# Buffering of the expert-weight broadcast tiles in the mixture-of-experts stage, and the loop order of the step that scales the hidden activations

A Trainium2 kernel in Tile, reviewed for correctness before it was run.

## The reference

~~~python
import numpy as np
import jax
import jax.numpy as jnp
def _softmax(x, axis=-1):
    return jax.nn.softmax(x, axis=axis)
def _gelu(x):
    return jax.nn.gelu(x, approximate=True)
def _silu(x):
    return jax.nn.silu(x)
def _sigmoid(x):
    return jax.nn.sigmoid(x)
def _layernorm(x, axis=-1, eps=1e-05):
    m = jnp.mean(x, axis=axis, keepdims=True)
    v = jnp.var(x, axis=axis, keepdims=True)
    return (x - m) / jnp.sqrt(v + eps)
def _scatter_add(tgt, idx, src, axis=0):
    return tgt.at[idx].add(src)
def _segment_sum(src, seg, n):
    return jax.ops.segment_sum(src, seg, n)
kernel_name = 'mk_hybrid_d1_jaxref_r8_fd0317'
def setup_inputs(seed: int=0):
    np.random.seed(seed)
    _w = jnp.asarray
    def _L0_attn_a_setup():
        import jax, jax.numpy as jnp
        import numpy as np
        HIDDEN = 512
        NH = 32
        NKV = 8
        HD = 128
        GS = 128
        BASE = 10000.0
        B, S = (2, 256)
        def _dequant(codes, scales):
            w = codes.astype(jnp.float32) - 8.0
            return w * jnp.repeat(scales, GS, axis=0)
        def _rope(x):
            s, d = (x.shape[2], x.shape[3])
            pos = jnp.arange(s, dtype=jnp.float32)
            inv_freq = 1.0 / BASE ** (jnp.arange(0, d, 2, dtype=jnp.float32) / d)
            f = pos[:, None] * inv_freq[None, :]
            cos = jnp.cos(f)[None, None]
            sin = jnp.sin(f)[None, None]
            xe = x[..., ::2]
            xo = x[..., 1::2]
            re = xe * cos - xo * sin
            ro = xo * cos + xe * sin
            return jnp.stack([re, ro], axis=-1).reshape(x.shape)
        key = jax.random.key(seed)
        ks = jax.random.split(key, 9)
        def codes(k, i, o):
            return jax.random.randint(k, (i, o), 0, 16, dtype=jnp.int32)
        def scales(k, i, o):
            return jax.random.uniform(k, (i // GS, o), dtype=jnp.float32) * 0.02
        return {'hidden_states': jax.random.normal(ks[0], (B, S, HIDDEN), jnp.float32), 'q_codes': codes(ks[1], HIDDEN, NH * HD), 'q_scales': scales(ks[2], HIDDEN, NH * HD), 'k_codes': codes(ks[3], HIDDEN, NKV * HD), 'k_scales': scales(ks[4], HIDDEN, NKV * HD), 'v_codes': codes(ks[5], HIDDEN, NKV * HD), 'v_scales': scales(ks[6], HIDDEN, NKV * HD), 'o_codes': codes(ks[7], NH * HD, HIDDEN), 'o_scales': scales(ks[8], NH * HD, HIDDEN)}
    _L0_attn_a_in = _L0_attn_a_setup()
    def _L0_attn_b_setup():
        import math
        import jax, jax.numpy as jnp
        import numpy as np
        D_MODEL = 512
        N_HEADS = 32
        N_KV_HEADS = 8
        D_HEAD = D_MODEL // N_HEADS
        GROUP = N_HEADS // N_KV_HEADS
        ROPE = dict(rope_theta=500000.0, factor=32.0, hi_freq_factor=4.0, lo_freq_factor=1.0, original_context_length=1024)
        def _rope_cos_sin(head_dim, pos, dtype):
            idx = jnp.arange(0, head_dim, 2, dtype=jnp.float32) / head_dim
            freq = 1.0 / (2.0 * math.pi) * ROPE['rope_theta'] ** (-idx)
            factor, lo, hi = (ROPE['factor'], ROPE['lo_freq_factor'], ROPE['hi_freq_factor'])
            L0 = ROPE['original_context_length']
            freq_low, freq_high = (lo / L0, hi / L0)
            freq_scaled = jnp.where(freq < freq_low, freq / factor, freq)
            smooth = jnp.clip((L0 * freq - lo) / (hi - lo), 0.0, 1.0)
            freq_smooth = (1.0 - smooth) * (freq / factor) + smooth * freq
            is_mid = (freq >= freq_low) & (freq <= freq_high)
            freq = jnp.where(is_mid, freq_smooth, freq_scaled)
            phase = 2.0 * math.pi * pos.astype(jnp.float32)[:, None] * freq[None, :]
            emb = jnp.concatenate([phase, phase], axis=-1)
            return (jnp.cos(emb).astype(dtype), jnp.sin(emb).astype(dtype))
        def _rotate_half(x):
            h = x.shape[-1] // 2
            return jnp.concatenate([-x[..., h:], x[..., :h]], axis=-1)
        key = jax.random.key(seed)
        ks = jax.random.split(key, 5)
        B, T = (1, 256)
        s = 0.02
        return {'resid': jax.random.normal(ks[0], (B, T, D_MODEL), jnp.float32), 'Wq': jax.random.normal(ks[1], (D_MODEL, D_MODEL), jnp.float32) * s, 'Wk': jax.random.normal(ks[2], (D_MODEL, N_KV_HEADS * D_HEAD), jnp.float32) * s, 'Wv': jax.random.normal(ks[3], (D_MODEL, N_KV_HEADS * D_HEAD), jnp.float32) * s, 'Wo': jax.random.normal(ks[4], (D_MODEL, D_MODEL), jnp.float32) * s}
    _L0_attn_b_in = _L0_attn_b_setup()
    def _L0_ffn_setup():
        import jax, jax.numpy as jnp
        import numpy as np
        N_EXPERTS = 8
        TOP_K = 2
        D_MODEL = 512
        RANK = 64
        key = jax.random.key(seed)
        k0, k1, k2, k3 = jax.random.split(key, 4)
        inputs = jax.random.normal(k0, (4, 256, D_MODEL), dtype=jnp.float32)
        gate_w = jax.random.normal(k1, (N_EXPERTS, D_MODEL), dtype=jnp.float32) * 0.02
        lora_A = jax.random.normal(k2, (N_EXPERTS, RANK, D_MODEL), dtype=jnp.float32) * 0.02
        lora_B = jax.random.normal(k3, (N_EXPERTS, D_MODEL, RANK), dtype=jnp.float32) * 0.02
        return {'inputs': inputs, 'gate_w': gate_w, 'lora_A': lora_A, 'lora_B': lora_B}
    _L0_ffn_in = _L0_ffn_setup()
    _d = {'L0_attn_a_hidden_states': _L0_attn_a_in['hidden_states'], 'L0_attn_a_q_codes': _L0_attn_a_in['q_codes'], 'L0_attn_a_q_scales': _L0_attn_a_in['q_scales'], 'L0_attn_a_k_codes': _L0_attn_a_in['k_codes'], 'L0_attn_a_k_scales': _L0_attn_a_in['k_scales'], 'L0_attn_a_v_codes': _L0_attn_a_in['v_codes'], 'L0_attn_a_v_scales': _L0_attn_a_in['v_scales'], 'L0_attn_a_o_codes': _L0_attn_a_in['o_codes'], 'L0_attn_a_o_scales': _L0_attn_a_in['o_scales'], 'L0_attn_b_Wq': _L0_attn_b_in['Wq'], 'L0_attn_b_Wk': _L0_attn_b_in['Wk'], 'L0_attn_b_Wv': _L0_attn_b_in['Wv'], 'L0_attn_b_Wo': _L0_attn_b_in['Wo'], 'L0_ffn_gate_w': _L0_ffn_in['gate_w'], 'L0_ffn_lora_A': _L0_ffn_in['lora_A'], 'L0_ffn_lora_B': _L0_ffn_in['lora_B']}
    _x0 = _d['L0_attn_a_hidden_states']
    _d['L0_attn_a_hidden_states'] = jax.random.normal(jax.random.fold_in(jax.random.key(seed), 1), (2, 512, 512), dtype=_x0.dtype)
    del _x0
    return _d
def reference(L0_attn_a_hidden_states, L0_attn_a_q_codes, L0_attn_a_q_scales, L0_attn_a_k_codes, L0_attn_a_k_scales, L0_attn_a_v_codes, L0_attn_a_v_scales, L0_attn_a_o_codes, L0_attn_a_o_scales, L0_attn_b_Wq, L0_attn_b_Wk, L0_attn_b_Wv, L0_attn_b_Wo, L0_ffn_gate_w, L0_ffn_lora_A, L0_ffn_lora_B):
    def _L0_attn_a_ref(hidden_states, q_codes, q_scales, k_codes, k_scales, v_codes, v_scales, o_codes, o_scales):
        import jax, jax.numpy as jnp
        import numpy as np
        HIDDEN = 512
        NH = 32
        NKV = 8
        HD = 128
        GS = 128
        BASE = 10000.0
        B, S = (2, 256)
        def _dequant(codes, scales):
            w = codes.astype(jnp.float32) - 8.0
            return w * jnp.repeat(scales, GS, axis=0)
        def _rope(x):
            s, d = (x.shape[2], x.shape[3])
            pos = jnp.arange(s, dtype=jnp.float32)
            inv_freq = 1.0 / BASE ** (jnp.arange(0, d, 2, dtype=jnp.float32) / d)
            f = pos[:, None] * inv_freq[None, :]
            cos = jnp.cos(f)[None, None]
            sin = jnp.sin(f)[None, None]
            xe = x[..., ::2]
            xo = x[..., 1::2]
            re = xe * cos - xo * sin
            ro = xo * cos + xe * sin
            return jnp.stack([re, ro], axis=-1).reshape(x.shape)
        b, s, _ = hidden_states.shape
        q = hidden_states @ _dequant(q_codes, q_scales)
        k = hidden_states @ _dequant(k_codes, k_scales)
        v = hidden_states @ _dequant(v_codes, v_scales)
        q = q.reshape(b, s, NH, HD).transpose(0, 2, 1, 3)
        k = k.reshape(b, s, NKV, HD).transpose(0, 2, 1, 3)
        v = v.reshape(b, s, NKV, HD).transpose(0, 2, 1, 3)
        q = _rope(q)
        k = _rope(k)
        rf = NH // NKV
        k = jnp.repeat(k, rf, axis=1)
        v = jnp.repeat(v, rf, axis=1)
        scale = HD ** (-0.5)
        causal = jnp.tril(jnp.ones((s, s), dtype=bool))
        mask = jnp.where(causal, 0.0, -jnp.inf).astype(q.dtype)
        scores = jnp.einsum('bhqd,bhkd->bhqk', q, k) * scale + mask[None, None]
        attn = jax.nn.softmax(scores, axis=-1)
        out = jnp.einsum('bhqk,bhkd->bhqd', attn, v)
        out = out.transpose(0, 2, 1, 3).reshape(b, s, NH * HD)
        return out @ _dequant(o_codes, o_scales)
    def _L0_attn_b_ref(resid, Wq, Wk, Wv, Wo):
        import math
        import jax, jax.numpy as jnp
        import numpy as np
        D_MODEL = 512
        N_HEADS = 32
        N_KV_HEADS = 8
        D_HEAD = D_MODEL // N_HEADS
        GROUP = N_HEADS // N_KV_HEADS
        ROPE = dict(rope_theta=500000.0, factor=32.0, hi_freq_factor=4.0, lo_freq_factor=1.0, original_context_length=1024)
        def _rope_cos_sin(head_dim, pos, dtype):
            idx = jnp.arange(0, head_dim, 2, dtype=jnp.float32) / head_dim
            freq = 1.0 / (2.0 * math.pi) * ROPE['rope_theta'] ** (-idx)
            factor, lo, hi = (ROPE['factor'], ROPE['lo_freq_factor'], ROPE['hi_freq_factor'])
            L0 = ROPE['original_context_length']
            freq_low, freq_high = (lo / L0, hi / L0)
            freq_scaled = jnp.where(freq < freq_low, freq / factor, freq)
            smooth = jnp.clip((L0 * freq - lo) / (hi - lo), 0.0, 1.0)
            freq_smooth = (1.0 - smooth) * (freq / factor) + smooth * freq
            is_mid = (freq >= freq_low) & (freq <= freq_high)
            freq = jnp.where(is_mid, freq_smooth, freq_scaled)
            phase = 2.0 * math.pi * pos.astype(jnp.float32)[:, None] * freq[None, :]
            emb = jnp.concatenate([phase, phase], axis=-1)
            return (jnp.cos(emb).astype(dtype), jnp.sin(emb).astype(dtype))
        def _rotate_half(x):
            h = x.shape[-1] // 2
            return jnp.concatenate([-x[..., h:], x[..., :h]], axis=-1)
        B, T, _ = resid.shape
        q = (resid @ Wq).reshape(B, T, N_HEADS, D_HEAD).transpose(0, 2, 1, 3)
        k = (resid @ Wk).reshape(B, T, N_KV_HEADS, D_HEAD).transpose(0, 2, 1, 3)
        v = (resid @ Wv).reshape(B, T, N_KV_HEADS, D_HEAD).transpose(0, 2, 1, 3)
        cos, sin = _rope_cos_sin(D_HEAD, jnp.arange(T), resid.dtype)
        cos = cos[None, None]
        sin = sin[None, None]
        q = q * cos + _rotate_half(q) * sin
        k = k * cos + _rotate_half(k) * sin
        qg = q.reshape(B, N_KV_HEADS, GROUP, T, D_HEAD)
        att = jnp.einsum('bhgqd,bhkd->bhgqk', qg.astype(jnp.float32), k.astype(jnp.float32)) / math.sqrt(D_HEAD)
        causal = jnp.tril(jnp.ones((T, T), dtype=bool))
        att = jnp.where(causal[None, None, None], att, -jnp.inf)
        probs = jax.nn.softmax(att, axis=-1).astype(resid.dtype)
        ctx = jnp.einsum('bhgqk,bhkd->bhgqd', probs, v)
        out = ctx.reshape(B, N_HEADS, T, D_HEAD).transpose(0, 2, 1, 3).reshape(B, T, D_MODEL)
        return out @ Wo
    def _L0_ffn_ref(inputs, gate_w, lora_A, lora_B):
        import jax, jax.numpy as jnp
        import numpy as np
        N_EXPERTS = 8
        TOP_K = 2
        D_MODEL = 512
        RANK = 64
        x = inputs.reshape(-1, inputs.shape[-1])
        T = x.shape[0]
        gate_probs = jax.nn.softmax(x @ gate_w.T, axis=-1)
        weights, sel = jax.lax.top_k(gate_probs, TOP_K)
        weights = weights / jnp.sum(weights, axis=-1, keepdims=True)
        w_full = jnp.zeros((T, N_EXPERTS), dtype=x.dtype).at[jnp.arange(T)[:, None], sel].add(weights)
        out = jnp.zeros((T, D_MODEL), dtype=x.dtype)
        for e in range(N_EXPERTS):
            y = x @ lora_A[e].T @ lora_B[e].T
            out = out + w_full[:, e:e + 1] * y
        return out.reshape(inputs.shape[:-1] + (D_MODEL,))
    x = L0_attn_a_hidden_states
    x = x + _L0_attn_a_ref(_layernorm(x, axis=-1), L0_attn_a_q_codes, L0_attn_a_q_scales, L0_attn_a_k_codes, L0_attn_a_k_scales, L0_attn_a_v_codes, L0_attn_a_v_scales, L0_attn_a_o_codes, L0_attn_a_o_scales)
    x = x + _L0_ffn_ref(_layernorm(x, axis=-1), L0_ffn_gate_w, L0_ffn_lora_A, L0_ffn_lora_B)
    x = x + _L0_attn_b_ref(_layernorm(x, axis=-1), L0_attn_b_Wq, L0_attn_b_Wk, L0_attn_b_Wv, L0_attn_b_Wo)
    x = x + _L0_ffn_ref(_layernorm(x, axis=-1), L0_ffn_gate_w, L0_ffn_lora_A, L0_ffn_lora_B)
    return x
_drawn_inputs = setup_inputs
def setup_inputs(seed=0):
    import zlib
    import numpy as np
    out = dict(_drawn_inputs(seed))
    spreads = {}
    factors = {'L0_attn_b_Wq': 8.0, 'L0_attn_b_Wk': 8.0}
    for name, (base, spread) in spreads.items():
        noise = np.random.default_rng([zlib.crc32(name.encode()), seed]).standard_normal(out[name].shape)
        drawn = base * np.exp(spread * noise) if base else spread * noise
        out[name] = jnp.asarray(drawn.astype(out[name].dtype))
    for name, factor in factors.items():
        out[name] = (out[name] * factor).astype(out[name].dtype)
    return out
~~~

## The kernel before

This version deadlocked:

~~~text
DeadlockException: Deadlock detected!
Tile rc_qb_0_0_8222 (needed by I-8224, InstTensorTensor from kernel.py::450) is waiting for a slot of tag 't' of pool 'temps' (bufs=4); all of that tag's slots are held by we_f1_1_0_8206, we_f1_1_1_8208, we_f1_1_2_8210, we_f1_1_3_8212.
Tile pkv_b_0_0_8228 (needed by I-8229, InstMatmult from kernel.py::477) is waiting for a slot of tag 'x' of pool 'ps_x' (bufs=2); all of that tag's slots are held by ph_f1_1_0_8215, pq_b_0_0_8175.
Tile hT_f1_1_8214 (needed by I-8241, InstTensorCopy from kernel.py::424) is waiting for a slot of tag 'xnT' of pool 'xnT' (bufs=2); all of that tag's slots are held by xnT_b_0_8090, xnT_f1_1_8081.
If the tiles on a line above must be live at the same time, raise bufs= for their tag or give some of them another tag.
  line 712, in kernel: with tile.TileContext(nc) as tc:
~~~

~~~python
from contextlib import ExitStack
import numpy as np
import concourse.bass as bass
import concourse.tile as tile
from concourse import mybir
from concourse.bass import ts
from concourse.masks import make_causal_mask, make_identity
from concourse._compat import with_exitstack
F32 = mybir.dt.float32
I32 = mybir.dt.int32
F32R = mybir.dt.float32r
AF = mybir.ActivationFunctionType
ALU = mybir.AluOpType
AX = mybir.AxisListType
PSUM = bass.MemoryType.PSUM
P = 128
B, S, DM = 2, 512, 512
NT = S // P
NC = DM // P
A_NH, A_NKV, A_HD = 32, 8, 128
A_G = A_NH // A_NKV
U = 512
B_NH, B_NKV, B_HD = 32, 8, 16
B_G = B_NH // B_NKV
STRIP = 32
NCH = B_NH // 4
NE, RANK = 8, 64
EPS = 1e-5
MASK = -1e30
@with_exitstack
def kernel_body(
    ctx: ExitStack,
    tc: tile.TileContext,
    x_in: bass.AP,
    q_codes: bass.AP,
    q_scales: bass.AP,
    k_codes: bass.AP,
    k_scales: bass.AP,
    v_codes: bass.AP,
    v_scales: bass.AP,
    o_codes: bass.AP,
    o_scales: bass.AP,
    wq_b: bass.AP,
    wkv_b: bass.AP,
    wo_b: bass.AP,
    gate_w: bass.AP,
    lora_a: bass.AP,
    lora_b: bass.AP,
    rope_a: bass.AP,
    rope_b: bass.AP,
    out: bass.AP,
):
    nc = tc.nc
    const = ctx.enter_context(tc.tile_pool(name="const", bufs=1))
    big = ctx.enter_context(tc.tile_pool(name="big", bufs=2))
    small = ctx.enter_context(tc.tile_pool(name="small", bufs=4))
    x = {}
    def load_x(which):
        for b in range(B):
            xb = big.tile([P, NT, DM], F32, tag="big", name=f"x_{which}_{b}")
            for t in range(NT):
                nc.sync.dma_start(xb[:, t, :], x_in[b, ts(t, P), :])
                x[b, t] = xb[:, t, :]
    load_x("a")
    ident = const.tile([P, P], F32, tag="ident", name="ident")
    make_identity(nc, ident)
    mask = const.tile([P, P], F32, tag="mask", name="mask")
    make_causal_mask(nc, mask, MASK)
    eps = const.tile([P, 1], F32, tag="eps", name="eps")
    nc.gpsimd.memset(eps, EPS)
    order = const.tile([P, NE], F32, tag="order", name="order")
    for e in range(NE):
        nc.gpsimd.memset(order[:, e : e + 1], float(NE - e))
    def norm_transposed(b, which, pool, tag, take=None):
        var = small.tile([P, NT, 2], F32, tag="mv", name=f"mv_{which}_{b}")
        for t in range(NT):
            st = small.tile([P, 6], F32, tag="st", name=f"st_{which}_{b}_{t}")
            nc.vector.bn_stats(st, x[b, t])
            nc.vector.bn_aggr(var[:, t, :], st)
        std = small.tile([P, NT], F32, tag="std", name=f"std_{which}_{b}")
        nc.scalar.activation(std, var[:, :, 1], AF.Sqrt, bias=eps)
        rstd = small.tile([P, NT], F32, tag="rstd", name=f"rstd_{which}_{b}")
        nc.vector.reciprocal(rstd, std)
        xT = None if take else xtp.tile([P, NC, S], F32, tag="xnT", name=f"xnT_{which}_{b}")
        for t in range(NT):
            xn = x[b, t] if take else lnp.tile([P, DM], F32, tag="xn", name=f"xn_{which}_{b}_{t}")
            nc.vector.tensor_scalar(
                xn, x[b, t], var[:, t, 0:1], rstd[:, t : t + 1], ALU.subtract, ALU.mult
            )
            pt = pool.tile([P, NC, P], F32, tag=tag, name=f"pxT_{which}_{b}_{t}")
            for c in range(NC):
                nc.tensor.transpose(pt[:, c, :], xn[:, ts(c, P)], ident)
            if take:
                take(t, pt)
            else:
                nc.scalar.copy(xT[:, :, ts(t, P)], pt)
        return xT
    with ExitStack() as actx:
        wpool = actx.enter_context(tc.tile_pool(name="w", bufs=4))
        wkvp = actx.enter_context(tc.tile_pool(name="wkv", bufs=2))
        xp = actx.enter_context(tc.tile_pool(name="xa", bufs=1))
        kvp = actx.enter_context(tc.tile_pool(name="kv", bufs=4))
        tabs = actx.enter_context(tc.tile_pool(name="tabs", bufs=1))
        rp = actx.enter_context(tc.tile_pool(name="rope", bufs=2))
        qtp = actx.enter_context(tc.tile_pool(name="qT", bufs=4))
        pp = actx.enter_context(tc.tile_pool(name="p", bufs=2))
        ptp = actx.enter_context(tc.tile_pool(name="pT", bufs=2))
        atp = actx.enter_context(tc.tile_pool(name="attnT", bufs=2))
        ps_mm = actx.enter_context(tc.tile_pool(name="ps_mm", bufs=2, space=PSUM))
        ps_sc = actx.enter_context(tc.tile_pool(name="ps_sc", bufs=2, space=PSUM))
        ps_tp = actx.enter_context(tc.tile_pool(name="ps_tp", bufs=2, space=PSUM))
        ps_o = actx.enter_context(tc.tile_pool(name="ps_o", bufs=2, space=PSUM))
        def own_scales(scales, rows, what):
            sc = rp.tile([P, P], F32, tag="own", name=f"rows_{what}")
            nc.sync.dma_start(sc[:rows], scales.rearrange("u (r d) -> (u r) d", d=P))
            tp = ps_tp.tile([P, P], F32, tag="tp", name=f"ps_s_{what}")
            nc.tensor.transpose(tp[:, :rows], sc[:rows], ident[:rows, :rows])
            own = tabs.tile([P, P], F32, tag=f"s{what}", name=f"s_{what}")
            nc.vector.tensor_copy(own[:, :rows], tp[:, :rows])
            return own
        def whole(codes, u, what, pool=wpool):
            cd = big.tile([P, NC * U], I32, tag="big", name=f"codes_{what}_{u}")
            nc.sync.dma_start(cd, codes[u])
            w = pool.tile([P, NC, U], F32R, tag="w", name=f"w_{what}_{u}")
            nc.scalar.activation(w.rearrange("p c n -> p (c n)"), cd, AF.Copy, bias=-8.0)
            return w
        def halves(src, hi, lo):
            nc.scalar.copy(hi, src)
            nc.vector.tensor_tensor(lo, src, hi.bitcast(F32), ALU.subtract)
        own = {
            "k": own_scales(k_scales, 2 * 4 * NC, "k"),
            "v": own_scales(v_scales, 2 * 4 * NC, "v"),
            "q": own_scales(q_scales, 8 * 4 * NC, "q"),
        }
        so = own_scales(o_scales, A_NH * NC, "o")
        tab = tabs.tile([P, 2, S], F32, tag="tab", name="tab")
        nc.sync.dma_start(tab, rope_a)
        tri = tabs.tile([P, S], F32, tag="tri", name="tri")
        nc.gpsimd.memset(tri[:, : S - P], 0.0)
        nc.gpsimd.tensor_copy(tri[:, S - P :], mask)
        xh, xl = {}, {}
        for b in range(B):
            xh[b] = xp.tile([P, NC, S], F32R, tag=f"xh{b}", name=f"xh_{b}")
            xl[b] = xp.tile([P, NC, S], F32R, tag=f"xl{b}", name=f"xl_{b}")
            norm_transposed(
                b, "a", ps_tp, "tp",
                lambda t, pt, b=b: halves(pt, xh[b][:, :, ts(t, P)], xl[b][:, :, ts(t, P)]),
            )
        acc = {b: xp.tile([P, NC, S], F32, tag=f"acc{b}", name=f"acc_{b}") for b in range(B)}
        def projected(kind, w, u, h, b, nm):
            r = rp.tile([P, S], F32, tag=f"r{kind}", name=f"r_{nm}")
            for c in range(NC):
                ps = ps_mm.tile([P, S], F32, tag="mm", name=f"ps_{nm}_{c}")
                nc.tensor.matmul(ps, w[:, c, ts(h, A_HD)], xh[b][:, c, :], start=True, stop=False)
                nc.tensor.matmul(ps, w[:, c, ts(h, A_HD)], xl[b][:, c, :], start=False, stop=True)
                n = (u * NC + c) * 4 + h
                s = own[kind][:, n : n + 1]
                if c == 0:
                    nc.scalar.activation(r, ps, AF.Copy, scale=s)
                else:
                    nc.vector.scalar_tensor_tensor(r, ps, s, r, ALU.mult, ALU.add)
                yield
            return r
        def rotated(dst, kind, w, u, h, b, nm):
            r = yield from projected(kind, w, u, h, b, nm)
            rs = rp.tile([P, S], F32, tag=f"rs{kind}", name=f"rs_{nm}")
            nc.vector.tensor_tensor(rs[0:64], r[64:128], tab[64:128, 1, :], ALU.mult)
            nc.vector.tensor_tensor(rs[64:128], r[0:64], tab[0:64, 1, :], ALU.mult)
            nc.gpsimd.tensor_tensor(r, r, tab[:, 0, :], ALU.mult)
            nc.gpsimd.tensor_tensor(dst, r, rs, ALU.add)
            yield
        def values_of(dst, w, u, h, b, nm):
            r = yield from projected("v", w, u, h, b, nm)
            tp = ps_tp.tile([P, NT, P], F32, tag="tp", name=f"tp_{nm}")
            for t in range(NT):
                nc.tensor.transpose(tp[:, t, :], r[:, ts(t, P)], ident)
            nc.scalar.copy(dst, tp)
            yield
        def softmaxed(prs, qT, kT, nm):
            for i in range(NT):
                n = (i + 1) * P
                if i % 2 == 0:
                    den = small.tile([P, 2], F32, tag="den", name=f"den_{nm}_{i}")
                sc = ps_sc.tile([P, S], F32, tag="sc", name=f"sc_{nm}_{i}")
                nc.tensor.matmul(sc[:, :n], qT[:, ts(i, P)], kT[:, :n], start=True, stop=True)
                nmx = small.tile([P, 1], F32, tag="nmx", name=f"nmx_{nm}_{i}")
                nc.vector.tensor_tensor_reduce(
                    sc[:, :n], sc[:, :n], tri[:, S - n :], -(A_HD**-0.5), 3e38,
                    ALU.add, ALU.min, nmx,
                )
                pr = pp.tile([P, n], F32, tag=f"p{i}", name=f"p_{nm}_{i}")
                nc.scalar.activation(
                    pr, sc[:, :n], AF.Exp, bias=nmx, scale=-1.0,
                    accum_out=den[:, i % 2 : i % 2 + 1],
                )
                prs.append(pr)
                if i % 2:
                    rden = small.tile([P, 2], F32, tag="rden", name=f"rden_{nm}_{i}")
                    nc.vector.reciprocal(rden, den)
                    for j in (i - 1, i):
                        nc.gpsimd.tensor_scalar(
                            prs[j], prs[j], rden[:, j % 2 : j % 2 + 1], 1.0, ALU.mult, ALU.mult
                        )
                yield
        def weighted(ah, al, prs, v, nm):
            pT = ptp.tile([P, NT, S], F32, tag="pT", name=f"pT_{nm}")
            for i in range(NT):
                tp = ps_tp.tile([P, NT, P], F32, tag="tp", name=f"tp_{nm}_{i}")
                for j in range(i + 1):
                    nc.tensor.transpose(tp[:, j, :], prs[i][:, ts(j, P)], ident)
                nc.scalar.copy(pT[:, 0 : i + 1, ts(i, P)], tp[:, 0 : i + 1, :])
                yield
            av = ps_tp.tile([P, S], F32, tag="tp", name=f"av_{nm}")
            for j in range(NT):
                nc.tensor.matmul(
                    av[:, j * P :], v[:, j, :], pT[:, j, j * P :], start=(j == 0), stop=(j == NT - 1)
                )
            halves(av, ah, al)
            yield
        def output(w, h, head, b, ah, al, nm):
            for n in range(NC):
                ps = ps_o.tile([P, S], F32, tag="o", name=f"ps_o_{nm}_{n}")
                nc.tensor.matmul(ps, w[:, h, ts(n, P)], ah, start=True, stop=False)
                nc.tensor.matmul(ps, w[:, h, ts(n, P)], al, start=False, stop=True)
                s, to = so[:, head * NC + n : head * NC + n + 1], acc[b][:, n, :]
                if head == 0:
                    nc.scalar.activation(to, ps, AF.Copy, scale=s)
                elif n == 0:
                    part = rp.tile([P, S], F32, tag="part", name=f"part_{nm}")
                    nc.scalar.activation(part, ps, AF.Copy, scale=s)
                    nc.gpsimd.tensor_tensor(to, to, part, ALU.add)
                else:
                    nc.vector.scalar_tensor_tensor(to, ps, s, to, ALU.mult, ALU.add)
                yield
        def in_turn(*stages):
            stages = list(stages)
            while stages:
                stages = [st for st in stages if next(st, stages) is not stages]
        kTs, vs, wkv = {}, {}, {}
        def keys_values(g):
            u, h = divmod(g, 4)
            if h == 0:
                wkv["k"] = whole(k_codes, u, "k", wkvp)
                wkv["v"] = whole(v_codes, u, "v", wkvp)
            for b in range(B):
                kTs[g, b] = kvp.tile([P, S], F32, tag="kT", name=f"kT_{g}_{b}")
                vs[g, b] = kvp.tile([P, NT, P], F32, tag="v", name=f"v_{g}_{b}")
                yield from rotated(kTs[g, b], "k", wkv["k"], u, h, b, f"k_{g}_{b}")
                yield from values_of(vs[g, b], wkv["v"], u, h, b, f"v_{g}_{b}")
        def some(stage, n):
            for _ in range(n):
                next(stage, None)
                yield
        in_turn(keys_values(0))
        units = [(g, b, h) for g in range(A_NKV) for b in range(B) for h in range(A_G)]
        wq, wo, qTs, prs, ats = {}, {}, {}, {}, {}
        for n in range(len(units) + 4):
            turn = []
            def at(lag):
                if 0 <= n - lag < len(units):
                    g, b, h = units[n - lag]
                    return (g, b, h, f"{g}_{b}_{h}")
            if at(3):
                g, b, h, nm = at(3)
                ats[g, b, h] = [
                    atp.tile([P, S], F32R, tag=f"a{k}", name=f"a{k}_{nm}") for k in "hl"
                ]
                turn.append(weighted(*ats[g, b, h], prs.pop((g, b, h)), vs[g, b], nm))
            if at(0):
                g, b, h, nm = at(0)
                if (b, h) == (0, 0):
                    wq[g] = whole(q_codes, g, "q")
                    wo[g] = whole(o_codes, g, "o")
                    more = keys_values(g + 1) if g + 1 < A_NKV else iter(())
                qTs[g, b, h] = qtp.tile([P, S], F32, tag="qT", name=f"qT_{nm}")
                turn.append(rotated(qTs[g, b, h], "q", wq[g], g, h, b, f"q_{nm}"))
            if at(4):
                g, b, h, nm = at(4)
                turn.append(output(wo[g], h, g * A_G + h, b, *ats.pop((g, b, h)), nm))
            if at(2):
                g, b, h, nm = at(2)
                prs[g, b, h] = []
                turn.append(softmaxed(prs[g, b, h], qTs.pop((g, b, h)), kTs[g, b], nm))
            turn.append(some(more, 3))
            in_turn(*turn)
        load_x("r")
        for b in range(B):
            for t in range(NT):
                tp = ps_tp.tile([P, NC, P], F32, tag="tp", name=f"px_{b}_{t}")
                for n in range(NC):
                    nc.tensor.transpose(tp[:, n, :], acc[b][:, n, ts(t, P)], ident)
                nc.vector.tensor_tensor(
                    x[b, t], x[b, t], tp.rearrange("p n f -> p (n f)"), ALU.add
                )
    xtp = ctx.enter_context(tc.tile_pool(name="xnT", bufs=2))
    w2 = ctx.enter_context(tc.tile_pool(name="w2", bufs=1))
    gw = w2.tile([P, NC, NE], F32, tag="gw", name="gw")
    nc.sync.dma_start(gw, gate_w)
    la = w2.tile([P, NC, NE * RANK], F32, tag="la", name="la")
    nc.sync.dma_start(la, lora_a.rearrange("(c p) n -> p c n", p=P))
    lb = w2.tile([P, NC, DM], F32, tag="lb", name="lb")
    nc.sync.dma_start(lb, lora_b.rearrange("(c p) n -> p c n", p=P))
    wq2 = w2.tile([P, NC, DM], F32, tag="wq2", name="wq2")
    nc.sync.dma_start(wq2, wq_b.rearrange("(c p) n -> p c n", p=P))
    wkv2 = w2.tile([P, NC, 256], F32, tag="wkv2", name="wkv2")
    nc.sync.dma_start(wkv2, wkv_b.rearrange("(c p) n -> p c n", p=P))
    wo2 = w2.tile([P, B_G, DM], F32, tag="wo2", name="wo2")
    for kh in range(2):
        for s in range(4):
            nc.sync.dma_start(
                wo2[s * STRIP + kh * B_HD : s * STRIP + (kh + 1) * B_HD, :, :],
                wo_b[ts(kh * 4 + s, B_G * B_HD), :].rearrange("(g d) n -> d g n", d=B_HD),
            )
    tabb = w2.tile([P, NT, 4, B_HD], F32, tag="tabb", name="tabb")
    nc.sync.dma_start(tabb, rope_b)
    tri = w2.tile([P, S], F32, tag="tri", name="tri")
    nc.gpsimd.memset(tri[:, : S - P], 0.0)
    nc.gpsimd.tensor_copy(tri[:, S - P :], mask)
    qpads = {
        (b, t): w2.tile([P, B_NH, STRIP], F32, tag=f"qpad{b}{t}", name=f"qpad_{b}_{t}")
        for b in range(B)
        for t in range(NT)
    }
    kpads = [w2.tile([P, B_NKV, STRIP], F32, tag=f"kpad{n}", name=f"kpad_{n}") for n in range(2)]
    vpads = [
        w2.tile([P, NT, 2, 4, STRIP], F32, tag=f"vpad{n}", name=f"vpad_{n}") for n in range(B)
    ]
    for pad in (*qpads.values(), *kpads, *vpads):
        nc.gpsimd.memset(pad, 0.0)
    for pad in kpads:
        nc.gpsimd.memset(pad[:, :, B_HD : B_HD + 1], -1.0)
    pick = w2.tile([P, B * NCH, 2, B * NCH], F32, tag="pick", name="pick")
    nc.gpsimd.memset(pick, 0.0)
    for n in range(B * NCH):
        nc.gpsimd.memset(pick[:, n, :, n : n + 1], 1.0)
    temps = ctx.enter_context(tc.tile_pool(name="temps", bufs=4))
    gate = ctx.enter_context(tc.tile_pool(name="gate", bufs=1))
    bp = ctx.enter_context(tc.tile_pool(name="b", bufs=1))
    qtp = ctx.enter_context(tc.tile_pool(name="qT2", bufs=4))
    ptp = ctx.enter_context(tc.tile_pool(name="pT2", bufs=16))
    ps_sc = ctx.enter_context(tc.tile_pool(name="ps_sc2", bufs=4, space=PSUM))
    ps_nd = ctx.enter_context(tc.tile_pool(name="ps_nd", bufs=1, space=PSUM))
    ps_x = ctx.enter_context(tc.tile_pool(name="ps_x", bufs=2, space=PSUM))
    def norm_parts(b, which):
        var = small.tile([P, NT, 2], F32, tag="mv", name=f"mv_{which}_{b}")
        for t in range(NT):
            st = small.tile([P, 6], F32, tag="st", name=f"st_{which}_{b}_{t}")
            nc.vector.bn_stats(st, x[b, t])
            nc.vector.bn_aggr(var[:, t, :], st)
        std = small.tile([P, NT], F32, tag="std", name=f"std_{which}_{b}")
        nc.scalar.activation(std, var[:, :, 1], AF.Sqrt, bias=eps)
        rstd = small.tile([P, NT], F32, tag="rstd", name=f"rstd_{which}_{b}")
        nc.vector.reciprocal(rstd, std)
        yield
        xT = xtp.tile([P, NC, S], F32, tag="xnT", name=f"xnT_{which}_{b}")
        for t in range(NT):
            xn = temps.tile([P, DM], F32, tag="t", name=f"xn_{which}_{b}_{t}")
            nc.vector.tensor_scalar(
                xn, x[b, t], var[:, t, 0:1], rstd[:, t : t + 1], ALU.subtract, ALU.mult
            )
            pt = ps_x.tile([P, NC, P], F32, tag="x", name=f"pxT_{which}_{b}_{t}")
            for c in range(NC):
                nc.tensor.transpose(pt[:, c, :], xn[:, ts(c, P)], ident)
            nc.scalar.copy(xT[:, :, ts(t, P)], pt)
            yield
        return xT
    def experts(b, which, store):
        xT = yield from norm_parts(b, which)
        nm = f"{which}_{b}"
        def st(tag, n=1):
            return gate.tile([P, NT, n], F32, tag=tag, name=f"{tag}_{nm}")
        def each(a):
            return a.to_broadcast([P, NT, NE])
        lg = ps_x.tile([P, NT, NE], F32, tag="x", name=f"lg_{nm}")
        for t in range(NT):
            for c in range(NC):
                nc.tensor.matmul(
                    lg[:, t, :], xT[:, c, ts(t, P)], gw[:, c, :], start=(c == 0), stop=(c == NC - 1)
                )
        mx, pr, den, rden = st("gmx"), st("gp", NE), st("gden"), st("grden")
        nc.vector.tensor_reduce(mx, lg, AX.X, ALU.max)
        nc.vector.tensor_tensor(pr, lg, each(mx), ALU.subtract)
        nc.scalar.activation(pr, pr, AF.Exp)
        nc.vector.tensor_reduce(den, pr, AX.X, ALU.add)
        nc.vector.reciprocal(rden, den)
        nc.vector.tensor_tensor(pr, pr, each(rden), ALU.mult)
        yield
        best, hot = [], []
        left = pr
        for n in range(2):
            m, key, km, oh = st(f"m{n}"), st(f"key{n}", NE), st(f"km{n}"), st(f"oh{n}", NE)
            nc.vector.tensor_reduce(m, left, AX.X, ALU.max)
            nc.vector.tensor_tensor(key, left, each(m), ALU.is_equal)
            nc.vector.tensor_tensor(
                key, key, order.unsqueeze(1).to_broadcast([P, NT, NE]), ALU.mult
            )
            nc.vector.tensor_reduce(km, key, AX.X, ALU.max)
            nc.vector.tensor_tensor(oh, key, each(km), ALU.is_equal)
            best.append(m)
            hot.append(oh)
            if n == 0:
                left = st("left", NE)
                nc.vector.scalar_tensor_tensor(left, oh, -2.0, pr, ALU.mult, ALU.add)
        tot, rtot, w = st("tot"), st("rtot"), st("gw", NE)
        nc.vector.tensor_tensor(tot, best[0], best[1], ALU.add)
        nc.vector.reciprocal(rtot, tot)
        nc.vector.tensor_tensor(w, hot[0], hot[1], ALU.add)
        nc.vector.tensor_tensor(w, w, pr, ALU.mult)
        nc.vector.tensor_tensor(w, w, each(rtot), ALU.mult)
        we = []
        for t in range(NT):
            wt = temps.tile([P, NE, RANK], F32, tag="t", name=f"we_{nm}_{t}")
            nc.gpsimd.tensor_copy(wt, w[:, t, :].unsqueeze(2).to_broadcast([P, NE, RANK]))
            we.append(wt.rearrange("p e r -> p (e r)"))
        hT = xtp.tile([P, NC, S], F32, tag="xnT", name=f"hT_{nm}")
        for er in range(NC):
            ph = ps_x.tile([P, S], F32, tag="x", name=f"ph_{nm}_{er}")
            for c in range(NC):
                nc.tensor.matmul(
                    ph, la[:, c, ts(er, P)], xT[:, c, :], start=(c == 0), stop=(c == NC - 1)
                )
                if c % 2:
                    yield
            nc.scalar.copy(hT[:, er, :], ph)
        for er in range(NC):
            tp = ps_x.tile([P, NT, P], F32, tag="x", name=f"wT_{nm}_{er}")
            for t in range(NT):
                nc.tensor.transpose(tp[:, t, :], we[t][:, ts(er, P)], ident)
            nc.vector.tensor_tensor(
                hT[:, er, :], hT[:, er, :], tp.rearrange("p t n -> p (t n)"), ALU.mult
            )
            yield
        for t in range(NT):
            py = ps_x.tile([P, DM], F32, tag="x", name=f"py_{nm}_{t}")
            for c in range(NC):
                nc.tensor.matmul(
                    py, hT[:, c, ts(t, P)], lb[:, c, :], start=(c == 0), stop=(c == NC - 1)
                )
                if c % 2:
                    yield
            nc.vector.tensor_tensor(x[b, t], x[b, t], py, ALU.add)
            if store:
                nc.sync.dma_start(out[b, ts(t, P), :], x[b, t])
    def rope_heads(pad, ps, nh, t, first, nm):
        hd = B_HD // 2
        src = ps.rearrange("p (h d) -> p h d", d=B_HD)
        rc = temps.tile([P, B_NH, B_HD], F32, tag="t", name=f"rc_{nm}")
        rs = temps.tile([P, B_NH, B_HD], F32, tag="t", name=f"rs_{nm}")
        cos, sin = tabb[:, t, first : first + 1, :], tabb[:, t, first + 1 : first + 2, :]
        nc.vector.tensor_tensor(rc[:, :nh], src, cos.to_broadcast([P, nh, B_HD]), ALU.mult)
        for to, of in ((0, hd), (hd, 0)):
            nc.vector.tensor_tensor(
                rs[:, :nh, to : to + hd],
                src[:, :, of : of + hd],
                sin[:, :, to : to + hd].to_broadcast([P, nh, hd]),
                ALU.mult,
            )
        nc.gpsimd.tensor_tensor(pad[:, :, :B_HD], rc[:, :nh], rs[:, :nh], ALU.add)
    kTs = {}
    def projections(b):
        xT = yield from norm_parts(b, "b")
        kT = kTs[b] = bp.tile([P, 2, S], F32, tag=f"kT{b}", name=f"kT_b_{b}")
        v = vpads[b]
        for t in range(NT):
            nm = f"b_{b}_{t}"
            kpad = kpads[t % 2]
            pq = ps_x.tile([P, DM], F32, tag="x", name=f"pq_{nm}")
            for c in range(NC):
                nc.tensor.matmul(
                    pq, xT[:, c, ts(t, P)], wq2[:, c, :], start=(c == 0), stop=(c == NC - 1)
                )
                if c % 2:
                    yield
            rope_heads(qpads[b, t], pq, B_NH, t, 2, f"q{nm}")
            pkv = ps_x.tile([P, DM], F32, tag="x", name=f"pkv_{nm}")
            for c in range(NC):
                nc.tensor.matmul(
                    pkv[:, :256], xT[:, c, ts(t, P)], wkv2[:, c, :], start=(c == 0), stop=(c == NC - 1)
                )
            rope_heads(kpad, pkv[:, 0:128], B_NKV, t, 0, f"k{nm}")
            for kh in range(2):
                nc.scalar.copy(
                    v[:, t, kh, :, kh * B_HD : (kh + 1) * B_HD],
                    pkv[:, 128 + kh * 64 : 192 + kh * 64].rearrange("p (s d) -> p s d", d=B_HD),
                )
            yield
            tp = ps_x.tile([P, 2, P], F32, tag="x", name=f"tpk_{nm}")
            kf = kpad.rearrange("p h d -> p (h d)")
            for c in range(2):
                nc.tensor.transpose(tp[:, c, :], kf[:, ts(c, P)], ident)
            nc.scalar.copy(kT[:, :, ts(t, P)], tp)
            yield
    def transposed(b, g, which):
        qT = qtp.tile([P, 2, S], F32, tag="qT", name=f"qT_b_{b}_{g}_{which}")
        for kh in range(2):
            tp = ps_x.tile([P, NT, P], F32, tag="x", name=f"tpq_b_{b}_{g}_{kh}_{which}")
            ch = kh * B_G + g
            for t in range(NT):
                qf = qpads[b, t].rearrange("p h d -> p (h d)")
                nc.tensor.transpose(tp[:, t, :], qf[:, ts(ch, P)], ident)
            nc.scalar.copy(qT[:, kh, :], tp.rearrange("p t q -> p (t q)"))
        return qT
    items = [(0, 0), (0, 1), (1, 0), (0, 2), (1, 1), (0, 3), (1, 2), (1, 3)]
    STEPS, LEAD, HELD = 12, 15, 2
    qTm, qTp, nums, oNs = {}, {}, {}, {}
    den = ps_nd.tile([P, S], F32, tag="den", name="den_b")
    def maxima():
        for b, g in items:
            qT, kT = qTm.pop((b, g)), kTs[b]
            for i, khs in ((3, (0,)), (3, (1,)), (2, (0,)), (2, (1,)), (1, (0, 1)), (0, (0, 1))):
                n = (i + 1) * P
                for s in range(4):
                    sc = ps_sc.tile([P, S], F32, tag="sc", name=f"sc_b_{b}_{g}_{i}_{khs[0]}_{s}")
                    for m, kh in enumerate(khs):
                        nc.tensor.matmul(
                            sc[:, m * n : (m + 1) * n],
                            qT[s * STRIP : s * STRIP + B_HD, kh, ts(i, P)],
                            kT[s * STRIP : s * STRIP + B_HD, kh, :n],
                            start=True,
                            stop=True,
                        )
                    for m, kh in enumerate(khs):
                        one = sc[:, m * n : (m + 1) * n]
                        head = (kh * B_G + g) * 4 + s
                        nc.vector.tensor_tensor_reduce(
                            one, one, tri[:, S - n :], 1.0, -3e38, ALU.add, ALU.max,
                            qpads[b, i][:, head, B_HD : B_HD + 1],
                        )
                    yield
    due = []
    def probabilities():
        for b, g in items:
            qT, kT = qTp.pop((b, g)), kTs[b]
            pTs = {}
            for j, khs in ((0, (0,)), (0, (1,)), (1, (0,)), (1, (1,)), (2, (0, 1)), (3, (0, 1))):
                n = S - j * P
                for s in (2, 3, 0, 1):
                    st = ps_sc.tile([P, S], F32, tag="sc", name=f"st_b_{b}_{g}_{j}_{khs[0]}_{s}")
                    pT = ptp.tile([P, S], F32, tag="pT", name=f"pT_b_{b}_{g}_{j}_{khs[0]}_{s}")
                    for m, kh in enumerate(khs):
                        nc.tensor.matmul(
                            st[:, m * n : (m + 1) * n],
                            kT[s * STRIP : s * STRIP + B_HD + 1, kh, ts(j, P)],
                            qT[s * STRIP : s * STRIP + B_HD + 1, kh, j * P :],
                            start=True,
                            stop=True,
                        )
                    w = n * len(khs)
                    nc.scalar.activation(pT[:, :w], st[:, :w], AF.Exp)
                    diag = pT[:, :w].rearrange("p (m n) -> p m n", n=n)[:, :, :P]
                    nc.gpsimd.affine_select(
                        diag, diag, [[0, len(khs)], [1, P]], ALU.is_ge, 0.0,
                        base=0, channel_multiplier=-1,
                    )
                    for m, kh in enumerate(khs):
                        pTs[j, kh, s] = pT[:, m * n : (m + 1) * n]
                    if s == 1:
                        for kh in khs:
                            pT4 = [pTs.pop((j, kh, r)) for r in range(4)]
                            due.append(lambda a=(b, g, j, kh, pT4): weighted_b(*a))
                            due.append(lambda a=(b, g, j, kh, pT4): summed(*a))
                    yield
    def weighted_b(b, g, j, kh, pT):
        first, last = j == kh == 0, j == NT - 1 and kh == 1
        if first:
            nums[b, g] = ps_nd.tile([P, S], F32, tag="num", name=f"num_b_{b}_{g}")
        for s in range(4):
            nc.tensor.matmul(
                nums[b, g][ts(s, STRIP), j * P :], vpads[b][:, j, kh, s, :], pT[s],
                start=first, stop=last,
            )
        if last:
            oNs[b, g] = bp.tile([P, S], F32, tag=f"oN{b}{g}", name=f"oN_b_{b}_{g}")
            nc.scalar.copy(oNs[b, g], nums.pop((b, g)))
    def summed(b, g, j, kh, pT):
        one = pick[:, b * NCH + kh * B_G + g].rearrange("p r c -> p (r c)")
        for s in range(4):
            nc.tensor.matmul(
                den[ts(s, STRIP), j * P :], one, pT[s],
                start=j == kh == 0 and (b, g) == items[0],
                stop=j == NT - 1 and kh == 1 and (b, g) == items[-1],
            )
    def output_b(b):
        rden = temps.tile([P, S], F32, tag="t", name=f"rden_b_{b}")
        nc.vector.reciprocal(rden, den)
        yield
        for g in range(B_G):
            rb = temps.tile([P, S], F32, tag="t", name=f"rb_b_{b}_{g}")
            rows = [b * NCH + kh * B_G + g for kh in range(2) for _ in range(B_HD)]
            nc.vector.stream_shuffle(rb, rden, rows)
            nc.vector.tensor_tensor(oNs[b, g], oNs[b, g], rb, ALU.mult)
            yield
        for i in range(NT):
            po = ps_x.tile([P, DM], F32, tag="x", name=f"po_{b}_{i}")
            for g in range(B_G):
                nc.tensor.matmul(
                    po, oNs[b, g][:, ts(i, P)], wo2[:, g, :], start=(g == 0), stop=(g == B_G - 1)
                )
                if g % 2:
                    yield
            nc.vector.tensor_tensor(x[b, i], x[b, i], po, ALU.add)
    def run(*stages):
        stages = list(stages)
        while stages:
            stages = [st for st in stages if next(st, stages) is not stages]
    def chain(*stages):
        for st in stages:
            yield from st
    run(experts(0, "f1", False))
    run(experts(1, "f1", False), projections(0))
    side = projections(1)
    ms, ps = maxima(), probabilities()
    total = len(items) * STEPS
    col = 0.0
    for step in range(total + LEAD):
        for lead in (0, 2):
            k, at = divmod(step + lead, STEPS)
            if at == 0 and k < len(items) and (lead or step == 0):
                qTm[items[k]] = transposed(*items[k], "m")
        k, at = divmod(step - STEPS, STEPS)
        if at == 1 and 0 <= k < len(items):
            qTp[items[k]] = transposed(*items[k], "p")
        for _ in range(2):
            if step < total:
                next(ms)
            if LEAD <= step:
                next(ps)
        col += 4 / 3
        while col >= 1:
            col -= 1
            if len(due) > HELD:
                due.pop(0)()
        if len(due) > 16:
            due.pop(0)()
        for _ in range(2):
            next(side, None)
        if step == LEAD + 6 * STEPS + 2:
            while due:
                due.pop(0)()
            run(side)
            side = chain(output_b(0), experts(0, "f2", True))
    while due:
        due.pop(0)()
    run(side, chain(output_b(1), experts(1, "f2", True)))
def _rope_a():
    f4 = np.float32
    inv = (f4(1.0) / f4(10000.0) ** (np.arange(0, A_HD, 2, dtype=f4) / f4(A_HD))).astype(f4)
    f = np.arange(S, dtype=f4)[:, None] * inv[None, :]
    cos, sin = np.cos(f.astype(np.float64)).T, np.sin(f.astype(np.float64)).T
    c, s = np.concatenate([cos, cos]), np.concatenate([sin, -sin])
    return np.ascontiguousarray(np.stack([c, s], axis=1).astype(f4))
def _rope_b():
    f4 = np.float32
    theta, factor, hi, lo, length = f4(500000.0), f4(32.0), f4(4.0), f4(1.0), f4(1024.0)
    idx = np.arange(0, B_HD, 2, dtype=f4) / f4(B_HD)
    freq = (f4(1.0 / (2.0 * np.pi)) * theta ** (-idx)).astype(f4)
    low, high = f4(1.0 / 1024.0), f4(4.0 / 1024.0)
    scaled = np.where(freq < low, freq / factor, freq)
    smooth = np.clip((length * freq - lo) / (hi - lo), f4(0.0), f4(1.0))
    mid = (f4(1.0) - smooth) * (freq / factor) + smooth * freq
    freq = np.where((freq >= low) & (freq <= high), mid, scaled).astype(f4)
    phase = (f4(2.0 * np.pi) * np.arange(S, dtype=f4))[:, None] * freq[None, :]
    cos, sin = np.cos(phase.astype(np.float64)), np.sin(phase.astype(np.float64))
    c, s = np.concatenate([cos, cos], axis=1), np.concatenate([-sin, sin], axis=1)
    scale = B_HD**-0.5
    tab = np.stack([c, s, c * scale, s * scale], axis=1).astype(f4)
    return np.ascontiguousarray(tab.reshape(NT, P, 4, B_HD).transpose(1, 0, 2, 3))
def _codes_in(codes, split):
    a = codes.reshape(NC, P, -1, U)
    if split:
        a = a.reshape(NC, P, -1, 4, A_HD // 2, 2).swapaxes(4, 5)
    return a.reshape(NC, P, -1, U).transpose(2, 1, 0, 3).reshape(-1, P, NC * U)
def _scales_in(scales, split):
    a = scales
    if split:
        a = a.reshape(NC, -1, 4, A_HD // 2, 2).swapaxes(3, 4)
    return a.reshape(NC, -1, U).transpose(1, 0, 2).reshape(-1, NC * U)
def kernel(**inputs):
    import concourse.bacc as _bacc
    from concourse.bass_utils import run_bass_kernel_spmd as _run
    a = {name: np.asarray(v) for name, v in inputs.items()}
    pa, pb, pf = "L0_attn_a_", "L0_attn_b_", "L0_ffn_"
    laid = {"x": a[pa + "hidden_states"]}
    for w in "qkv":
        laid[w + "_codes"] = _codes_in(a[f"{pa}{w}_codes"], w != "v")
        laid[w + "_scales"] = _scales_in(a[f"{pa}{w}_scales"], w != "v")
    laid["o_codes"] = (
        a[pa + "o_codes"].reshape(A_NKV, A_G, P, DM).transpose(0, 2, 1, 3).reshape(A_NKV, P, A_G * DM)
    )
    laid["o_scales"] = a[pa + "o_scales"].reshape(A_NKV, A_G * DM)
    laid["wq_b"] = (
        a[pb + "Wq"].reshape(DM, 2, 4, B_G, B_HD).transpose(0, 1, 3, 2, 4).reshape(DM, DM)
    )
    laid["wkv_b"] = np.concatenate([a[pb + "Wk"], a[pb + "Wv"]], axis=1)
    laid["wo_b"] = a[pb + "Wo"]
    laid["gate_w"] = a[pf + "gate_w"].reshape(NE, NC, P).transpose(2, 1, 0)
    laid["lora_a"] = a[pf + "lora_A"].reshape(NE * RANK, DM).T
    laid["lora_b"] = a[pf + "lora_B"].transpose(0, 2, 1).reshape(NE * RANK, DM)
    laid["rope_a"] = _rope_a()
    laid["rope_b"] = _rope_b()
    nc = _bacc.Bacc("TRN2", target_bir_lowering=False, num_devices=1)
    arrays, args = {}, []
    for name, v in laid.items():
        v = np.ascontiguousarray(v)
        arrays[f"in_{name}_dram"] = v
        args.append(
            nc.dram_tensor(
                f"in_{name}_dram", v.shape, mybir.dt.from_np(v.dtype), kind="ExternalInput"
            ).ap()
        )
    args.append(nc.dram_tensor("out_0_dram", (B, S, DM), F32, kind="ExternalOutput").ap())
    with tile.TileContext(nc) as tc:
        kernel_body(tc, *args)
    r = _run(nc, [arrays], core_ids=[0])
    return r.results[0]["out_0_dram"]
~~~

## The change

The routing weights of the expert stage are broadcast to 512 columns per token tile and transposed so that they can scale the hidden activations `hT`. All four broadcast tiles used to be held together in the shared `temps` pool, which starved the rope temporaries of the attention projections running alongside. The new version builds each broadcast tile just before its use, in its own two-slot pool `we`. It walks the scaling step by token tile, so one tile is broadcast, transposed in four blocks and multiplied into `hT[:, :, ts(t, P)]` before the next begins.

~~~diff
--- before.py
+++ after.py
@@ -333,8 +333,9 @@
     nc.gpsimd.memset(pick, 0.0)
     for n in range(B * NCH):
         nc.gpsimd.memset(pick[:, n, :, n : n + 1], 1.0)
     temps = ctx.enter_context(tc.tile_pool(name="temps", bufs=4))
+    wep = ctx.enter_context(tc.tile_pool(name="we", bufs=2))
     gate = ctx.enter_context(tc.tile_pool(name="gate", bufs=1))
     bp = ctx.enter_context(tc.tile_pool(name="b", bufs=1))
     qtp = ctx.enter_context(tc.tile_pool(name="qT2", bufs=4))
     ptp = ctx.enter_context(tc.tile_pool(name="pT2", bufs=16))
@@ -406,13 +407,8 @@
         nc.vector.reciprocal(rtot, tot)
         nc.vector.tensor_tensor(w, hot[0], hot[1], ALU.add)
         nc.vector.tensor_tensor(w, w, pr, ALU.mult)
         nc.vector.tensor_tensor(w, w, each(rtot), ALU.mult)
-        we = []
-        for t in range(NT):
-            wt = temps.tile([P, NE, RANK], F32, tag="t", name=f"we_{nm}_{t}")
-            nc.gpsimd.tensor_copy(wt, w[:, t, :].unsqueeze(2).to_broadcast([P, NE, RANK]))
-            we.append(wt.rearrange("p e r -> p (e r)"))
         hT = xtp.tile([P, NC, S], F32, tag="xnT", name=f"hT_{nm}")
         for er in range(NC):
             ph = ps_x.tile([P, S], F32, tag="x", name=f"ph_{nm}_{er}")
             for c in range(NC):
@@ -421,15 +417,16 @@
                 )
                 if c % 2:
                     yield
             nc.scalar.copy(hT[:, er, :], ph)
-        for er in range(NC):
-            tp = ps_x.tile([P, NT, P], F32, tag="x", name=f"wT_{nm}_{er}")
-            for t in range(NT):
-                nc.tensor.transpose(tp[:, t, :], we[t][:, ts(er, P)], ident)
-            nc.vector.tensor_tensor(
-                hT[:, er, :], hT[:, er, :], tp.rearrange("p t n -> p (t n)"), ALU.mult
-            )
+        for t in range(NT):
+            we = wep.tile([P, NE, RANK], F32, tag="we", name=f"we_{nm}_{t}")
+            nc.gpsimd.tensor_copy(we, w[:, t, :].unsqueeze(2).to_broadcast([P, NE, RANK]))
+            wef = we.rearrange("p e r -> p (e r)")
+            tp = ps_x.tile([P, NC, P], F32, tag="x", name=f"wT_{nm}_{t}")
+            for er in range(NC):
+                nc.tensor.transpose(tp[:, er, :], wef[:, ts(er, P)], ident)
+            nc.vector.tensor_tensor(hT[:, :, ts(t, P)], hT[:, :, ts(t, P)], tp, ALU.mult)
             yield
         for t in range(NT):
             py = ps_x.tile([P, DM], F32, tag="x", name=f"py_{nm}_{t}")
             for c in range(NC):
~~~

## The check

The check is the build for the chip, then a run in the instruction-level simulator with its race detector on. The run must end, and the outputs must be finite and agree with the reference within bounds. The ways it can end:

A. it passes
B. a data race: two accesses to the same memory (SBUF, PSUM or DRAM) that nothing orders, a PSUM bank conflict among them
C. a semaphore race: a wait that different increments can meet, or an increment or clear that is not ordered with a wait and can change what the wait sees
D. deadlock or hang: instructions wait on each other for ever, whether the build finds the cycle, the simulator stops, or the run times out
E. NaN or inf turns up in an output or on the way
F. wrong values: finite, but they differ from the reference by more than the check allows
G. a read of memory that was never written or still holds another tile's data, or an access out of bounds
H. the build refuses the kernel: no space, an operand or instruction that the hardware rules do not allow, or a check of the builder such as low-precision accumulation
I. the chip stops the program with an error

## The review, before the run

The build error had three lines, so each wait is traced again with the new code.

**Tag `t` of `temps` (4 slots).** The `we` tiles are gone from it. What remains in the interleaved run is `xn_*`, `rc_*` and `rs_*`. Each is freed by a transpose or by the gpsimd add in `rope_heads`. `rc_qb_0_0` now gets a slot, so `pq_b_0_0` can be evacuated. This line of the report is cured.

**Tag `we` (2 slots).** Each tile is written by the gpsimd copy, read by four transposes, then free. Safe taken alone.

**Tag `xnT` (2 slots, unchanged).** This place deserves the least trust. `run(experts(1, "f1", False), projections(0))` interleaves two generators that share `xtp`. Both pass `norm_parts` in rounds 1 to 5, so `xnT_f1_1` and `xnT_b_0` take both slots. `hT_f1_1` is a third tile of the tag, first written by `nc.scalar.copy(hT[:, er, :], ph)`. It needs one of these to end:
- `xnT_f1_1`, last read by the matmuls of `ph_f1_1_3`;
- `xnT_b_0`, last read by the matmuls of `pkv_b_0_3`.

**Tag `x` of `ps_x` (2 slots).** Each round runs the expert generator first, then the projection:
- round 6: `lg_f1_1`, `pq_b_0_0`
- round 7: `ph_f1_1_0`
- round 8: `pkv_b_0_0`
- round 9: `ph_f1_1_1`, then `tpk_b_0_0`
- round 10: `pq_b_0_1`
- round 11: `ph_f1_1_2`

`ph_f1_1_0` takes a slot and cannot be copied out, because `hT_f1_1` has no slot. The other slot passes from `pq_b_0_0` to `pkv_b_0_0`, which drains now that the rope temporaries have room. Next in the tag's order is `ph_f1_1_1`. Its matmuls run, but its copy also needs `hT_f1_1`.

Both PSUM slots are then held by `ph_f1_1_0` and `ph_f1_1_1`. `tpk_b_0_0` and everything after it waits. `ph_f1_1_2` and `ph_f1_1_3` cannot run, so `xnT_f1_1` stays live. `pq_b_0_1` to `pkv_b_0_3` cannot run, so `xnT_b_0` stays live. Hence `hT_f1_1` never gets a slot and the cycle closes. Reordering other ready work does not help, since tiles of a tag are first written in code order.

The edit removes the first line of the old report but leaves the `hT_f1_1` line as it was. The build should report waits for `tpk_b_0_0` on `x` and `hT_f1_1` on `xnT`. A third `xnT` slot would break this cycle.

**Other checks**
- `run(experts(0, "f1", False))` runs alone: `xnT_f1_0` and `hT_f1_0` fit two slots.
- Layout: `tp[:, er, :]` is the transpose of token tile t, expert-rank block er. It matches `hT[:, er, ts(t, P)]` in shape [128, 4, 128].
- PSUM: `tp` is 4 × 128 × 4 = 2048 bytes, one bank. Banks total 4 for `sc`, 2 for `den` and `num`, and 2 for `x`, making 8.
- The multiply has one PSUM input and one SBUF input, which the Trainium skill's PSUM page allows.
- `w` (gate tag `gw`, one slot) now lives until the last broadcast. The next `experts` call comes later, so nothing blocks there.
- SBUF: the second phase sums to about 207,000 bytes per partition including the new 4 KiB. The usable size is about 208 KiB, or 212,992 bytes, by the Trainium skill's SBUF page. It fits narrowly.
- Races and semaphores: Tile orders all these accesses by dependencies, and the change adds no manual synchronisation.
- Numerics: the same products are formed, only grouped by token tile.

A 2%, B 0.5%, C 0.5%, D 94%, E 0.5%, F 1%, G 0.5%, H 1%, I 0%.

Forecast: D

## The result

The version deadlocked.

~~~text
DeadlockException: Deadlock detected!
Tile we_f1_1_2_8327 (needed by I-8328, InstTensorCopy from kernel.py::423) is waiting for a slot of tag 'we' of pool 'we' (bufs=2); all of that tag's slots are held by we_f1_1_0_8290, we_f1_1_1_8300.
Tile hT_f1_1_8209 (needed by I-8236, InstTensorCopy from kernel.py::420) is waiting for a slot of tag 'xnT' of pool 'xnT' (bufs=2); all of that tag's slots are held by xnT_b_0_8093, xnT_f1_1_8084.
Tile tpk_b_0_0_8240 (needed by I-8241, InstMatmult from kernel.py::487) is waiting for a slot of tag 'x' of pool 'ps_x' (bufs=2); all of that tag's slots are held by ph_f1_1_0_8210, ph_f1_1_1_8237.
If the tiles on a line above must be live at the same time, raise bufs= for their tag or give some of them another tag.
  line 709, in kernel: with tile.TileContext(nc) as tc:
~~~

## The repair

A later version passed the same check. Against the failing version:

~~~diff
--- before.py
+++ after.py
@@ -338,7 +338,7 @@
     gate = ctx.enter_context(tc.tile_pool(name="gate", bufs=1))
     bp = ctx.enter_context(tc.tile_pool(name="b", bufs=1))
     qtp = ctx.enter_context(tc.tile_pool(name="qT2", bufs=4))
-    ptp = ctx.enter_context(tc.tile_pool(name="pT2", bufs=16))
+    ptp = ctx.enter_context(tc.tile_pool(name="pT2", bufs=12))
     ps_sc = ctx.enter_context(tc.tile_pool(name="ps_sc2", bufs=4, space=PSUM))
     ps_nd = ctx.enter_context(tc.tile_pool(name="ps_nd", bufs=1, space=PSUM))
     ps_x = ctx.enter_context(tc.tile_pool(name="ps_x", bufs=2, space=PSUM))
@@ -408,7 +408,7 @@
         nc.vector.tensor_tensor(w, hot[0], hot[1], ALU.add)
         nc.vector.tensor_tensor(w, w, pr, ALU.mult)
         nc.vector.tensor_tensor(w, w, each(rtot), ALU.mult)
-        hT = xtp.tile([P, NC, S], F32, tag="xnT", name=f"hT_{nm}")
+        hT = bp.tile([P, NC, S], F32, tag="hT", name=f"hT_{nm}")
         for er in range(NC):
             ph = ps_x.tile([P, S], F32, tag="x", name=f"ph_{nm}_{er}")
             for c in range(NC):
@@ -499,7 +499,7 @@
         return qT
     items = [(0, 0), (0, 1), (1, 0), (0, 2), (1, 1), (0, 3), (1, 2), (1, 3)]
     STEPS, LEAD, HELD = 12, 15, 2
-    qTm, qTp, nums, oNs = {}, {}, {}, {}
+    qTm, qTp, nums, oNs, dens = {}, {}, {}, {}, {}
     den = ps_nd.tile([P, S], F32, tag="den", name="den_b")
     def maxima():
         for b, g in items:
@@ -571,15 +571,21 @@
             nc.scalar.copy(oNs[b, g], nums.pop((b, g)))
     def summed(b, g, j, kh, pT):
         one = pick[:, b * NCH + kh * B_G + g].rearrange("p r c -> p (r c)")
+        start = j == kh == 0 and (b, g) in (items[0], items[6])
+        stop = j == NT - 1 and kh == 1 and (b, g) in (items[5], items[7])
         for s in range(4):
             nc.tensor.matmul(
-                den[ts(s, STRIP), j * P :], one, pT[s],
-                start=j == kh == 0 and (b, g) == items[0],
-                stop=j == NT - 1 and kh == 1 and (b, g) == items[-1],
+                den[ts(s, STRIP), j * P :], one, pT[s], start=start, stop=stop
             )
+        if stop:
+            dens[b] = bp.tile([P, S], F32, tag=f"dens{b}", name=f"dens_b_{b}")
+            if b == 0:
+                nc.vector.tensor_scalar_max(dens[b], den, 1e-30)
+            else:
+                nc.vector.tensor_tensor(dens[b], dens[0], den, ALU.add)
     def output_b(b):
         rden = temps.tile([P, S], F32, tag="t", name=f"rden_b_{b}")
-        nc.vector.reciprocal(rden, den)
+        nc.vector.reciprocal(rden, dens[b])
         yield
         for g in range(B_G):
             rb = temps.tile([P, S], F32, tag="t", name=f"rb_b_{b}_{g}")
~~~

## Which parts matter

Each of these was run through the same check:

- only the part of the repair at lines 341 to 341 (from `ptp = ctx.enter_context(tc.tile_pool(name="pT2", bufs=16))`) of the failing version: deadlocked, as before
- only the part of the repair at lines 411 to 411 (from `hT = xtp.tile([P, NC, S], F32, tag="xnT", name=f"hT_{nm}")`) of the failing version: was refused by the build ("ValueError: Not enough space for pool "pT2" with 32 kb per partition, max_allocated=0 in MemoryType.SB. There was 29.625 kb per partition left /   Pool allocated at kernel.py:341 /   line 710, in kernel: kernel_body(tc, *args)")
- only the part of the repair at lines 502 to 502 (from `qTm, qTp, nums, oNs = {}, {}, {}, {}`) of the failing version: deadlocked, as before
- the repair without its part at lines 341 to 341 (from `ptp = ctx.enter_context(tc.tile_pool(name="pT2", bufs=16))`) of the failing version: was refused by the build ("ValueError: Not enough space for pool "pT2" with 32 kb per partition, max_allocated=0 in MemoryType.SB. There was 25.625 kb per partition left /   Pool allocated at kernel.py:341 /   line 716, in kernel: kernel_body(tc, *args)")
- the repair without its part at lines 411 to 411 (from `hT = xtp.tile([P, NC, S], F32, tag="xnT", name=f"hT_{nm}")`) of the failing version: deadlocked, as before

## Why

**Lines at fault.** The expert stage takes `hT = xtp.tile([P, NC, S], F32, tag="xnT", name=f"hT_{nm}")` from `xtp`, which has `bufs=2`. Both generators in `run(experts(1, "f1", False), projections(0))` also hold an `xT` of that tag. The interleaving needs three slots and has two.

**Order of events.** Each round of `run` advances `experts` first, then `projections`. Rounds 1 to 5 are `norm_parts` in both, after which `xnT_f1_1` and `xnT_b_0` hold both slots. In code order, tag `x` (two slots) is then filled like this:
- round 6: `lg_f1_1`, `pq_b_0_0`
- round 7: `ph_f1_1_0`
- round 8: `pkv_b_0_0`
- round 9: the copy of `ph_f1_1_0` into `hT` (I-8236), `ph_f1_1_1`, `tpk_b_0_0` (I-8241)
- later: `pq_b_0_1` in round 10, `ph_f1_1_2` in 11, `ph_f1_1_3` in 13

I-8236 is the first write of `hT_f1_1`. It comes after the first writes of `xnT_f1_1` and `xnT_b_0` and waits for either to end. Their last readers come later in code: the matmuls of `ph_f1_1_3` and of `pkv_b_0_3`.

Those matmuls need slots of `x`, after `tpk_b_0_0`. I-8241 comes after the first writes of `ph_f1_1_0` and `ph_f1_1_1` and waits for one to be copied out. Both copies write `hT_f1_1`. The cycle closes.

The `we` line is a consequence. `we_f1_1_2` comes after `we_f1_1_0` and `we_f1_1_1` and waits for one of them to end. Their transposes write `wT` tiles, which follow `ph_f1_1_3` in tag `x`. Releasing `xnT_f1_1` needs no `we` tile. The repair keeps `bufs=2` for `we` and passes.

The change did end the old wait on tag `t`. The old report already had the `hT_f1_1` line with the same two holders, and the change left that tag alone.

**What the repair does.** `hT = bp.tile([P, NC, S], F32, tag="hT", ...)` gives `hT` its own slot. Each `ph` can then be copied out, so `x` drains. This is a real cure. The repair without this line deadlocked.

The line costs 4 × 512 × 4 bytes, or 8 KiB per partition. Alone it was refused, with 29.625 kb left for a 32 kb `pT2`. Changing `pT2` from 16 to 12 slots cuts its need to 24 kb. That line only makes room: alone it deadlocked, and the repair without it was refused.

The `dens` hunks touch no tag of the cycle. The line 502 part alone deadlocked, but as printed it covers the line of empty dicts and no more. The repair without line 411, which keeps the `dens` hunks, deadlocked too. By the code they serve another purpose. `output_b(0)` inverts all of `den` while the rows of `den` for (1, 3) are still zero. The repair closes the sum after `items[5]` and clamps it at 1e-30.

**Not settled.** The pair 341 and 411 without the `dens` hunks was not run. It should build past pool allocation (24 of 29.625 kb). Whether it would pass, or fail on the inverse of `den`, is not shown.

## On a chip

No program reaches a chip, because the build itself stops with `DeadlockException` inside `tile.TileContext`. This rests on the tool message; nothing shown runs these waits on hardware.

## The review in hindsight

The forecast was right, and so was the cause. The deciding step was "`hT_f1_1` is a third tile of the tag", followed by the round-by-round count of `ps_x`. That count put `ph_f1_1_0` and `ph_f1_1_1` in both slots with `tpk_b_0_0` next, exactly as the tool reported. Comparing with the old report's untouched `hT_f1_1` line also helped.

There are two gaps. The review's "Safe taken alone" for tag `we` was true as far as it went, but the review did not follow it into the jammed tag and predicted only two report lines. The `we` tiles are released by transposes into `ps_x` tiles, and that tag was the jammed one, so `we_f1_1_2` had to appear as well. It is a follow-on wait and does not change the verdict.

The second is that "A third `xnT` slot would break this cycle." was given without its cost in SBUF. The review's own sum left about 6,000 bytes free, and a slot of [128, 4, 512] fp32 takes 8,192. By the refusal message the failing version had 5.625 kb to spare beyond `pT2`, so that remedy alone would not fit (not run).

## What to carry to other kernels

When a deadlock report has several lines, trace after the edit, for each line, how its waiting tile now gets a slot; curing one line may leave the cycle standing. For generators run in turn, count the tiles of each shared tag that are live in the same round, and follow each PSUM tile to the slot its evacuation writes into. Before giving a tile its own slot, add its bytes to the pool sums: here the curing line was refused until another pool shrank.
